# A change to a kernel

A Trainium2 kernel in raw Bass. Each change is traced through the code before it is run; then its result is given, and at the end why.

## The inputs

The reference program's inputs, by name, type and shape:

~~~text
x: float32 [3125, 160]
src: int32 [103125]
dst: int32 [103125]
edge_attr_4: float32 [103125, 4]
edge_attr_64: float32 [103125, 64]
node_vec1: float32 [3125, 1]
L0_gnn_lin1_ws: float32 [64, 64]
L0_gnn_lin1_wv: float32 [32, 32]
L0_gnn_fc_w1: float32 [64, 64]
L0_gnn_fc_w2: float32 [64, 224]
L0_gnn_sc_ws: float32 [64, 96]
L0_gnn_sc_wv: float32 [32, 32]
L0_gnn_lin2_ws: float32 [96, 96]
L0_gnn_lin2_wv: float32 [128, 32]
L1_gnn_W1: float32 [64, 64]
L1_gnn_W2: float32 [32, 64]
L1_gnn_W3: float32 [64, 32]
L1_gnn_W4: float32 [32, 32]
L1_gnn_W5: float32 [32, 32]
L1_gnn_Ws: float32 [64, 64]
L1_gnn_Wv: float32 [32, 32]
~~~

## The kernel

This version passes the check below. Parts that the changes do not touch are left out, as marked.

~~~python
import numpy as np
from contextlib import ExitStack
import concourse.bass as bass
from concourse import mybir
F32 = mybir.dt.float32
I32 = mybir.dt.int32
ALU = mybir.AluOpType
ACT = mybir.ActivationFunctionType
AXX = mybir.AxisListType.X
RMAX = bass.bass_isa.ReduceOp.max
P = 128
N = 3125
E = 103125
NT = -(-N // P)
NPAD = NT * P
S_CH, V_CH = 64, 32
VC = 3 * V_CH
D = S_CH + VC
W_N = 2 * S_CH + 3 * V_CH
S_OUT = 96
PRE = S_OUT + VC
TILES = 7
CHUNKS = ((0, 4), (4, 7))
GROUP = TILES * P
UNROLL = 4
GROUPS = -(-E // GROUP)
ITERS = GROUPS // UNROLL
assert GROUPS == ITERS * UNROLL
E_PAD = GROUPS * GROUP
REAL = -(-E // P) - (GROUPS - 1) * TILES
# ... lines 31 to 33 left out
PAIR = UNROLL // HALVES
WIN = 32
ACC_W = NPAD + WIN
# ... lines 37 to 41 left out
SUM_N = (D, D)
PLANES = tuple(n // WIN for n in SUM_N)
S_ALL, V_ALL = S_OUT + S_CH, 2 * VC
assert S_OUT == VC
ROWS = (S_OUT, D // 2)
# ... lines 47 to 55 stand in the diff
assert LEAD == PERIOD - 1
ROW_TILES = (1, 2)
PARTS = (48, 48, 32)
SHARES = ((0, 12, 12, 12) + (12,) * 4 + (12, 12, 12, 8), (12,) * 8 + (12, 12, 8, 0))
AT_ONCE = 8
assert all(sum(n) == P for n in (PARTS, *SHARES))
LOAD_CHECK = "a transfer with a computed address is checked against the table's end"
def build(nc, x, node_vec, src_idx, src_rows0, src_rows1, src_by_row, node_id, dst_idx, edge_sh, edge_feat, ident, iota, lin_sc, lin_sc_scale,
          fc1, fc2, big0, big0_scale, l1_pair, l1_pair_scale, l1_out, l1_out_scale, out):
    table = [nc.dram_tensor(f"node_table_{l}", (NPAD, D), F32, kind="Internal").ap() for l in range(2)]
# ... lines 66 to 69 left out
    with ctx:
        def sb(name, shape, dt=F32):
            return ctx.enter_context(nc.sbuf_tensor(name, shape, dt))
        def ps(name, shape):
# ... lines 74 to 82 stand in the diff
        a_col = sb("a_col", [P, NT])
        src = sb("src", [P, GROUPS * TILES], I32)
        dst = sb("dst", [P, GROUPS * TILES], I32)
        rel = sb("rel", [P, GROUPS * TILES])
        sh = sb("sh", [P, GROUPS * TILES, 4])
        feat = sb("feat", [P, HALVES, PAIR * HID])
        first = sb("first", [P, GROUPS])
        least = sb("least", [P, 2, GROUPS])
        both = sb("both", [P, 2, GROUPS])
        span = sb("span", [1, GROUPS])
        place = sb("place", [1, GROUPS])
        place_i = sb("place_i", [1, GROUPS], I32)
        turns_f = sb("turns_f", [1, 1])
        turns_i = sb("turns_i", [1, 3], I32)
        zero = sb("zero", [P, 1])
        pool_sb = sb("pool_sb", [P, 2])
        eps_col = sb("eps_col", [P, 1])
        warm = sb("warm", [P, 1])
        ident_sb = sb("ident_sb", [P, P])
# ... lines 102 to 108 stand in the diff
        wout_k = sb("wout_k", [P, 2, D])
        pair = sb("pair", [P, 2 * PLANES[1], P])
        pair_k = sb("pair_k", [P, 2 * PLANES[1], P])
# ... lines 112 to 114 left out
        big1_sb = sb("big1_sb", [P, PLANES[1], D])
        stats = sb("stats", [P, NT, 6])
        mean_var = sb("mean_var", [P, NT, 2])
        rstd = sb("rstd", [P, NT])
        shift = sb("shift", [P, NT])
        sig = sb("sig", [P, 4, S_OUT])
        val = sb("val", [P, 4, D])
        g = sb("g", [P, UNROLL * TILES + 2, D])
        sel = sb("sel", [P, 2, TILES, 4 * WIN])
        turned_all = sb("turned", [P, UNROLL, PLANES[0], WIN])
        lin_sb = sb("lin_sb", [S_OUT, 2, UNROLL * WIN])
# ... lines 126 to 133 stand in the diff
        hid_ps = ps("hid_ps", [P, HID])
        sums = ps("sums", [P, 2, 512])
        mixed = ps("mixed", [P, 512])
        hot = mixed[:, 0:TILES * WIN].rearrange("p (t n) -> p t n", n=WIN)
        steps = mixed[:, TILES * WIN:(TILES + 1) * WIN]
        wanted = mixed[:, 512 - P:512]
        BANKS = 4
        CHUNK_N = [slice(c, min(c + 512, NPAD)) for c in range(0, NPAD, 512)]
        batches = [range(b, b + BATCH) for b in range(0, NT, BATCH)]
        x_in = [sem(f"x_in{b}") for b in range(len(batches))]
# ... lines 144 to 169 left out
        rows_out = sem("rows_out")
# ... lines 171 to 185 left out
        stats1_step = sem("stats1_step")
        var1_step = sem("var1_step")
        root1_done = sem("root1_done")
# ... lines 189 to 194 stand in the diff
        comp_done = sem("comp_done")
        comp_copied = sem("comp_copied")
        node1_done = sem("node1_done")
# ... lines 198 to 208 stand in the diff
            for t in tiles:
                last = nc.vector.bn_stats(stats[:, t, :], X[:, t, :])
            last.then_inc(stats_done, 1)
            dve.wait_ge(stats_done, n + 1)
            for t in tiles:
                last = nc.vector.bn_aggr(mean_var[:, t, :], stats[:, t, :])
            last.then_inc(var_done, 1)
        def root(act, tiles, n, var_done, root_done):
            at = slice(tiles[0], tiles[-1] + 1)
            act.wait_ge(var_done, n + 1)
            nc.scalar.activation(rstd[:, at], mean_var[:, at, 1], ACT.Sqrt, bias=eps_col[:, 0:1]).then_inc(root_done, 1)
        def invert(dve, tiles, n, root_done, half_done, ready):
            at = slice(tiles[0], tiles[-1] + 1)
            dve.wait_ge(root_done, n + 1)
            nc.vector.reciprocal(rstd[:, at], rstd[:, at]).then_inc(half_done, 1)
            dve.wait_ge(half_done, n + 1)
            nc.vector.scalar_tensor_tensor(out=shift[:, at], in0=mean_var[:, at, 0], scalar=-1.0, in1=rstd[:, at],
                                           op0=ALU.mult, op1=ALU.mult).then_inc(ready, 1)
        def normalise(t, ready):
            nc.scalar.activation(H[:, t, :], X[:, t, :], ACT.Relu, scale=rstd[:, t:t + 1], bias=shift[:, t:t + 1]).then_inc(ready, 1)
# ... lines 229 to 235 left out
        def sync_head(sp):
            sp.dma_start(X[:, 0:BATCH, :], x_v[:, 0:BATCH, :]).then_inc(x_in[0], 16)
            sp.dma_start(dst[:], dst_idx).then_inc(dst_in, 16)
            for b, tiles in enumerate(batches[1:], 1):
                sp.dma_start(X[:, tiles[0]:tiles[-1] + 1, :], x_v[:, tiles[0]:tiles[-1] + 1, :]).then_inc(x_in[b], 16)
# ... lines 241 to 247 left out
            for b, tiles in enumerate(batches):
                at = slice(tiles[0], tiles[-1] + 1)
                sp.wait_ge(rows_ready, tiles[-1] + 1)
                sp.dma_start(table_v[0][:, at, :], H[:, at, :]).then_inc(rows_out, 16)
# ... lines 252 to 259 left out
        def gpsimd_head(pool):
            nc.gpsimd.memset(acc0[:, :, NPAD:ACC_W], 0.0).then_inc(pad_clear, 1)
# ... lines 262 to 294 left out
        def vector_head(dve):
            then = Steps(dve, setup_step)
            by_group = dst[:].rearrange("p (g t) -> p g t", t=TILES)
            def rows(tiles):
                for t in tiles:
                    dve.wait_ge(lin_done, t + 1)
                    nc.vector.tensor_scalar(H[:, t, :], banks[:, t % BANKS, 0:D], a_col[:, t:t + 1], None,
                                            ALU.mult).then_inc(rows_ready, 1)
# ... lines 303 to 310 left out
            nc.vector.tensor_tensor(lin[:], lin[:], lin_k[:], ALU.mult).then_inc(lin_ready, 1)
# ... lines 312 to 338 left out
            nc.vector.tensor_scalar(turns_i[:, 2:3], turns_i[:, 1:2], 1.0, None, ALU.add).then_inc(turns_set, 1)
# ... lines 340 to 345 left out
        def windows(then):
            wide = [P, GROUPS, TILES]
# ... lines 348 to 352 left out
        def vector_self(dve):
            for j, at in enumerate(CHUNK_N):
                dve.wait_ge(sc_done[1], j + 1)
                nc.vector.tensor_copy(acc0[:, 1, at], sums[0:S_OUT, 1, 0:at.stop - at.start]).then_inc(sc_ready[1], 1)
            dve.wait_ge(big0_in, 32)
            nc.vector.tensor_tensor(big0_sb[:], big0_sb[:], big0_k, ALU.mult).then_inc(big0_ready, 1)
# ... lines 359 to 361 left out
        def scalar_self(act):
            for j, at in enumerate(CHUNK_N):
                act.wait_ge(sc_done[0], j + 1)
                nc.scalar.activation(acc0[:, 0, at], sums[0:S_OUT, 0, 0:at.stop - at.start], ACT.Copy).then_inc(sc_ready[0], 1)
            act.wait_ge(sc_done[1], len(CHUNK_N))
            nc.scalar.activation(acc[1][:, 0, :], zero[0:ROWS[1], :].to_broadcast([ROWS[1], ACC_W]), ACT.Copy).then_inc(acc1_clear, 1)
# ... lines 368 to 376 left out
        def tensor_head(pe):
            pe.wait_ge(lin_ready, 1)
            for t in range(NT + 1):
                if t < NT:
# ... lines 381 to 384 left out
                    nc.tensor.transpose(sums[:, t % 2, P:2 * P], H[:, t, D - P:D], ident_sb[:]).then_inc(hT_turned, 1)
                if t >= 1:
# ... lines 387 to 390 left out
                    for c, (of, cols) in enumerate(((slice(S_OUT, S_ALL), slice(0, S_CH)),
                                                    (slice(S_ALL, S_ALL + VC), slice(S_CH, D)))):
                        last = nc.tensor.matmul(banks[:, u % BANKS, cols], hT[:, c, u * P:(u + 1) * P], lin[:, of],
                                                start=True, stop=True)
                    last.then_inc(lin_done, 1)
            pe.wait_ge(turns_set, 1)
            pe.wait_ge(rows_ready, NT)
# ... lines 398 to 400 left out
        def edge_layer(layer):
            L = f"l{layer}_"
            own_weights = layer == 0
# ... lines 404 to 407 left out
            gathered = [sem(L + f"gathered{u}") for u in range(UNROLL)]
# ... lines 409 to 421 left out
            named_read = sem(L + "named_read")
            row_landed = [sem(L + f"row_landed{i}") for i in range(2)]
# ... lines 424 to 437 stand in the diff
            def passes(eng):
                total = eng.value_load(turns_i[0:1, 2:3], min_val=1, max_val=-(-N // WIN))
                return eng.Fori(0, total)
            def pass_over(eng, r):
                end = eng.snap(GROUPS * r + GROUPS)
                eng.wait_ge(acc_done, end)
                eng.sem_inc(pass_left, 1)
            def stages(eng, r, stage, last):
                q = eng.snap(ITERS * r)
                e = eng.snap(PERIODS * r + 0) - 1
                for it in range(LEAD):
                    f = eng.snap(q + it)
                    for o in range(UNROLL):
                        stage(f, it, o, UNROLL * it + o, it - LEAD, e, -1)
                with eng.Fori(0, PERIODS - 1) as k:
                    e = eng.snap(PERIODS * r + k)
                    for p in range(PERIOD):
                        it = eng.snap(PERIOD * k + (LEAD + p))
                        f = eng.snap(q + it)
# ... lines 457 to 469 left out
            def by_row_at(p, u, j):
                return j == TILES - 1 and u == UNROLL - 1 and 0 <= p < ROW_TILES[layer]
            def load_by_row(eng, i, k):
                eng.dma_start(by_row[i][:], src_by_row[bass.ds((PERIODS + 1) * i + k, 1), :]).then_inc(by_row_in[layer][i], 16)
            def fetch_rows(eng, which, i, a, b):
                to = slot(i, UNROLL - 1, TILES - 1)
                for c in range(a, b, AT_ONCE):
# ... lines 477 to 479 left out
                    for k, node in zip(range(c, d), nodes):
                        eng.dma_start(g[k:k + 1, to, :], table[layer][bass.ds(node, 1), :]).then_inc(row_landed[i], 16)
            def begin_rows(eng, i, f, e, again):
                if again:
                    eng.wait_ge(prod_done if own_weights else agg_done, eng.snap((2 if own_weights else 1) * UNROLL * f))
                eng.wait_ge(by_row_in[layer][i], eng.snap(16 * e + 16))
                eng.sem_inc(pass_left, 1)
            def sync(sp):
                if not own_weights:
                    load_named(sp, layer, 0)
# ... lines 490 to 496 stand in the diff
                        sync_turn(sp, sp.snap(q + part), part, part, e, 0)
                    with sp.Fori(1, PERIODS) as k:
                        e = sp.snap(PERIODS * r + k)
                        for part in range(PERIOD):
                            it = sp.snap(PERIOD * k + part)
# ... lines 502 to 508 stand in the diff
                    end = sp.snap(16 * f + 32)
                    if own_weights:
                        for h in range(HALVES):
                            sp.wait_ge(feat_in[h], end)
                    sp.wait_ge(named_in[layer], end)
                    rows_end(sp, 0, r)
            def rows_end(eng, i, r):
                eng.wait_ge(by_row_in[layer][i], eng.snap(16 * PERIODS * r + 16 * (PERIODS + 1)))
                eng.sem_inc(pass_left, 1)
            def sync_turn(sp, f, it, part, e, k):
                a, b = sum(PARTS[:part]), sum(PARTS[:part + 1])
                some = a + (b - a) // 4
# ... lines 521 to 527 stand in the diff
                if part == PERIOD - 1:
                    load_by_row(sp, 0, k + 1)
            def more_feat(sp, f, it, h):
                if own_weights:
                    used = sp.snap(UNROLL * f + (h + 1) * PAIR)
                    sp.wait_ge(hid_done, used)
                    if isinstance(it, int):
# ... lines 535 to 542 stand in the diff
                def gather(f, it, u):
                    if it:
                        used = pool.snap((2 if own_weights else 1) * (UNROLL * f + (u + 1 - UNROLL)))
# ... lines 546 to 561 stand in the diff
                        for u in range(UNROLL):
                            gather(f, it, u)
                    if own_weights:
                        nc.gpsimd.tensor_tensor(pool_sb[:, 1:2], pool_sb[:, 0:1], pool_sb[:, 0:1], ALU.add)
                    pass_over(pool, r)
            def scalar(act):
                def silu(f, o, s):
                    act.wait_ge(hid_done, UNROLL * f + (o + 1))
                    if s is None or s >= 2:
                        act.wait_ge(w_done, 2 * UNROLL * f + (2 * o - 2))
                    nc.scalar.activation(hid[:, o % 2, :], hid_ps[:], ACT.Silu,
                                         scale=float(S_CH) ** -0.5).then_inc(silu_done, 1)
# ... lines 574 to 582 stand in the diff
                            act.wait_ge(prod_done, 2 * UNROLL * f + 2 * free)
                        else:
                            act.wait_ge(agg_done, UNROLL * f + free)
                    nc.scalar.activation(g[:, slot(-1, u, TILES - 1), :], found_at[:, i, 0:D], ACT.Copy).then_inc(found_copied, 1)
                def row_part(f, it, o, s, p, e, k):
                    if ROW_TILES[layer] < 2 or o >= UNROLL or p < -1 or (p == PERIOD - 1 and s is not None):
                        return
                    part = (p + 1) % PERIOD
                    tile = e if part else e + 1
                    n = part * UNROLL + o
                    shares = SHARES[layer]
                    a, b = sum(shares[:n]), sum(shares[:n + 1])
# ... lines 595 to 598 left out
                        load_by_row(act, 1, k + 1)
                def stage(f, it, o, s, p, e, k):
                    if own_weights:
# ... lines 602 to 614 stand in the diff
                        if s is None or s + 1 < GROUPS:
                            silu(f, o + 1, None if s is None else s + 1)
                    if o % UNROLL == own_weights and (s is None or s >= UNROLL):
                        copy(f, 1 if o >= UNROLL else 0)
                    row_part(f, it, o, s, p, e, k)
                if ROW_TILES[layer] == 2:
                    load_by_row(act, 1, 0)
                with passes(act) as r:
                    stages(act, r, stage, GROUPS + 2)
                    if ROW_TILES[layer] == 2:
                        rows_end(act, 1, r)
            def vector(dve):
                def select(f, it, o, s):
                    if s is None or s >= 2:
# ... lines 629 to 631 left out
                    n = tiles_of(s)
                    at = bass.ds(UNROLL * TILES * it + TILES * o, n)
                    nc.vector.tensor_tensor(hot[:, 0:n, :], steps.unsqueeze(1).to_broadcast([P, n, WIN]),
                                            rel[:, at].unsqueeze(2).to_broadcast([P, n, WIN]),
                                            ALU.is_equal).then_inc(hot_done, 1)
                    dve.wait_ge(hot_done, UNROLL * f + (o + 1))
                    nc.vector.tensor_tensor(sel[:, o % 2, 0:n, :].rearrange("p t (k n) -> p t k n", k=4),
# ... lines 639 to 665 stand in the diff
                    b = min(b, tiles_of(s))
                    n = b - a
                    w = w_ps[:, h, 0:n, :]
# ... lines 669 to 674 left out
                    def scalars(at, h):
                        return nc.vector.tensor_tensor(blocks(at), w[:, :, h * S_CH:(h + 1) * S_CH].rearrange("p t (m c) -> p t m c", m=2),
                                                       rows[:, :, 0:S_CH].rearrange("p t (m c) -> p t m c", m=2), ALU.mult)
                    def vectors(at, j, i):
                        m = len(at)
                        nc.vector.tensor_tensor(
                            blocks(at),
                            w[:, :, 2 * S_CH + j * V_CH:2 * S_CH + (j + 1) * V_CH].unsqueeze(2).to_broadcast([P, n, m, V_CH]),
# ... lines 683 to 690 left out
                    scalars(AT_W2, 1).then_inc(prod_done, 1 if tiles_of(s) == TILES else 2)
# ... lines 692 to 697 left out
                def accumulate(f, it, some, end):
                    at = it if end else it - 1
                    bases = [dve.value_load(place_i[0:1, bass.ds(UNROLL * at + o, 1)], min_val=0, max_val=NPAD) for o in some]
                    for o, base in zip(some, bases):
# ... lines 702 to 705 left out
                        to = acc[layer][:, :, bass.ds(base, WIN)]
                        nc.vector.tensor_tensor(to, to, lin_out[:, :, o * WIN:(o + 1) * WIN], ALU.add).then_inc(acc_done, 1)
# ... lines 708 to 724 stand in the diff
                    if s is None or 1 <= s <= GROUPS:
                        turn(f, o - 1, None if s is None else s - 1)
# ... lines 727 to 729 left out
                    elif o >= 2 and (s is None or s >= UNROLL):
                        accumulate(f, it, range(2 * (o - 2), 2 * (o - 2) + 2), 0)
                with passes(dve) as r:
                    stages(dve, r, stage, GROUPS + 2)
# ... lines 734 to 737 left out
            def tensor(pe):
# ... lines 739 to 746 left out
                def edge_weights(f, o, h, s):
                    if h == 0:
                        pe.wait_ge(silu_done, UNROLL * f + (o + 1))
                    if s is None or s >= 1:
                        pe.wait_ge(prod_done, 2 * UNROLL * f + (2 * o + h - 1))
                    a, b = CHUNKS[h]
                    for j in range(2):
                        for part, k in ((TOP, 0), (LOW, 1)):
                            if 2 * h + j < len(part) and part[2 * h + j] < tiles_of(s):
                                at = slice(k * S_CH, (k + 1) * S_CH)
                                last = nc.tensor.matmul(w_ps[:, h, part[2 * h + j] - a, 0:W_N],
                                                        hid[at, o % 2, (2 * h + j) * P:(2 * h + j + 1) * P], fc2_sb[at, :],
                                                        tile_position=(k * S_CH, 0), start=True, stop=True)
                    last.then_inc(w_done, 1 if tiles_of(s) == TILES else 2)
                def aggregate(f, o, s, p, e):
                    n = tiles_of(s)
# ... lines 763 to 780 stand in the diff
                        if own_weights:
                            for k in range(4):
                                c, step = PLANE_AT[k]
                                at = slice(k * WIN, (k + 1) * WIN)
                                row = prod[:, o % 2, j, c * WIN:c * WIN + step * width]
                                row = row.rearrange("p (m s n) -> p m s n", s=step, n=WIN)[:, :, 0, :]
                                last = nc.tensor.matmul(sums[at, o % 2, 0:width].rearrange("p (m n) -> p m n", n=WIN),
                                                        sel[:, o % 2, j, at], row,
                                                        tile_position=(0, k * WIN), **first_last)
                        else:
# ... lines 791 to 802 stand in the diff
                    pe.wait_ge(turn_done, UNROLL * f + UNROLL * end)
                    for r in range(2):
                        of = PLANES_OF[layer][r]
                        for m in of:
                            last = nc.tensor.matmul(lin_ps[:, r, :].rearrange("p (u n) -> p u n", n=WIN),
                                                    big[:, m, r * rows_of:(r + 1) * rows_of], turned_all[:, :, m, :],
                                                    start=(m == of[0]), stop=(m == of[-1]))
                    last.then_inc(lin2_done, 1)
                def stage(f, it, o, s, p, e, k):
# ... lines 812 to 822 stand in the diff
                        if s is None or s < GROUPS:
                            edge_weights(f, o, 0, s)
                            if tiles_of(s) == TILES:
                                edge_weights(f, o, 1, s)
                        if s is None or s + 1 < GROUPS:
                            hidden(f, o + 1, None if s is None else s + 1)
                        if s == UNROLL - 1:
                            pe.wait_ge(big0_ready, 1)
                        if s is None or 1 <= s <= GROUPS:
                            aggregate(f, o - 1, before, p, e)
                    else:
                        if s is None or s < GROUPS:
                            aggregate(f, o, s, p, e)
                    if o % UNROLL == own_weights and (s is None or s >= UNROLL):
                        lin2(f, 1 if o >= UNROLL else 0)
                with passes(pe) as r:
                    stages(pe, r, stage, GROUPS + 2)
# ... lines 840 to 843 left out
        def tensor_mid(pe):
            for t in range(NT):
                if t >= BANKS:
                    pe.wait_ge(val_ready, t - BANKS + 1)
                for r in range(2):
                    last = nc.tensor.transpose(banks[:, t % BANKS, r * S_OUT:(r + 1) * S_OUT], acc0[:, r, t * P:(t + 1) * P],
                                               ident_sb[0:S_OUT, 0:S_OUT])
                last.then_inc(node0_done, 1)
            pe.wait_ge(val_ready, NT)
            pe.wait_ge(weights_ready, 1)
            for m in range(PLANES[1]):
                if m >= BANKS:
                    pe.wait_ge(comp_copied, m - BANKS + 1)
                for c in range(2):
                    last = nc.tensor.matmul(banks[:, m % BANKS, 0:D], pair[:, 2 * m + c, :], wout[:, c, :],
                                            start=(c == 0), stop=(c == 1))
                last.then_inc(comp_done, 1)
            pe.wait_ge(comp_copied, PLANES[1])
        def scalar_mid(act):
            def gate(t):
                act.wait_ge(node0_done, t + 1)
                if t >= BANKS:
# ... lines 866 to 890 stand in the diff
        def vector_mid(dve):
            n = 0
            for t in range(NT + 2):
                if t < NT:
# ... lines 895 to 899 left out
                    nc.vector.scalar_tensor_tensor(out=val[:, t % BANKS, 0:S_CH], in0=pre[:, 0:S_CH],
                                                   scalar=a_col[:, t:t + 1], in1=sig[:, t % BANKS, 0:S_CH],
                                                   op0=ALU.mult, op1=ALU.mult)
                    nc.vector.scalar_tensor_tensor(
                        out=val[:, t % BANKS, S_CH:D].rearrange("p (c i) -> p c i", i=3),
                        in0=pre[:, S_OUT:PRE].rearrange("p (c i) -> p c i", i=3), scalar=a_col[:, t:t + 1],
                        in1=sig[:, t % BANKS, S_CH:S_OUT].unsqueeze(2).to_broadcast([P, V_CH, 3]),
                        op0=ALU.mult, op1=ALU.mult).then_inc(val_ready, 1)
                u = t - 2
                if u >= 0:
                    dve.wait_ge(x_ready, u + 1)
                    last = nc.vector.bn_stats(stats[:, u, :], X[:, u, :])
                    if u == parts[n][-1]:
                        last.then_inc(stats1_step, 1)
                        dve.wait_ge(stats1_step, n + 1)
                        for v in parts[n]:
# ... lines 916 to 941 stand in the diff
                if b >= BANKS:
                    pe.wait_ge(y_ready, b - BANKS + 1)
                for t in tiles:
                    for r in range(2):
                        c = (t - tiles[0]) * D + r * ROWS[1]
                        last = nc.tensor.transpose(banks[:, b % BANKS, c:c + ROWS[1]], acc[1][:, r, t * P:(t + 1) * P],
                                                   ident_sb[0:ROWS[1], 0:ROWS[1]])
                last.then_inc(node1_done, 1)
        def vector_tail(dve):
            dve.wait_ge(added, 1)
            for b, tiles in enumerate(thirds):
                at = slice(tiles[0], tiles[-1] + 1)
                dve.wait_ge(node1_done, b + 1)
                got = banks[:, b % BANKS, 0:len(tiles) * D].rearrange("p (t c) -> p t c", c=D)
                nc.vector.scalar_tensor_tensor(out=X[:, at, :], in0=got, scalar=0.0, in1=X[:, at, :],
                                               op0=ALU.max, op1=ALU.add).then_inc(y_ready, 1)
        def store(eng, half):
            for b, tiles in enumerate(thirds):
                if b % 2 == half:
                    at = slice(tiles[0], tiles[-1] + 1)
                    eng.wait_ge(y_ready, b + 1)
                    eng.dma_start(out_v[:, at, :], X[:, at, :]).then_inc(y_out, 16)
        first_layer, second_layer = edge_layer(0), edge_layer(1)
        with nc.Block() as block:
# ... lines 966 to 974 left out
            def _(pool):
                gpsimd_head(pool)
                pool.wait_ge(src_in, 16)
                pool.sem_inc(src_seen, 1)
# ... lines 979 to 1005 left out
def _layer0_planes(ws, wv, sign):
    full = np.zeros((4, BLOCKS, WIN, PRE), np.float32)
    def put(k, at, half, to, weights):
        full[k, at[half], :, to] = weights
# ... lines 1010 to 1012 left out
    for i in range(3):
        a, b, own = (i + 1) % 3, (i + 2) % 3, slice(S_OUT + i, PRE, 3)
# ... lines 1015 to 1048 left out
    to = np.zeros((P, S_ALL + V_ALL), np.float32)
# ... lines 1050 to 1067 left out
def kernel(x, src, dst, edge_attr_4, edge_attr_64, node_vec1, L0_gnn_lin1_ws, L0_gnn_lin1_wv, L0_gnn_fc_w1,
# ... lines 1069 to 1073 left out
    def pad(v, n, mode="constant"):
# ... lines 1075 to 1078 left out
    by_tile = pad(edge_attr_64, E_PAD).reshape(GROUPS, TILES, P, S_CH).transpose(0, 3, 1, 2)
    feat = np.zeros((GROUPS, 2, S_CH, len(TOP), P), np.float32)
    feat[:, 0] = by_tile[:, :, TOP]
    feat[:, 1, :, 0:len(LOW)] = by_tile[:, :, LOW]
    feat = feat.reshape(GROUPS // PAIR, PAIR, P, HID).transpose(0, 2, 1, 3).reshape(GROUPS // PAIR, P, PAIR * HID)
# ... lines 1084 to 1087 left out
    fc1 = np.zeros((P, P), np.float32)
    fc2 = np.zeros((P, W_N), np.float32)
# ... lines 1090 to 1093 left out
    k_v = 64.0 ** -0.5 * 16.0 ** -0.5 * 128.0 ** -0.5
    ks = np.concatenate([_ones(k_s, 64, 96), _ones(k_s * 3.0 ** -0.5, 32, 96)])
    kv = np.concatenate([_ones(k_v, 96, 32), _ones(k_v * 2.0 ** -0.5, 32, 32)])
# ... lines 1097 to 1103 stand in the diff
        "x": pad(x, NPAD),
        "node_vec": np.ascontiguousarray(pad(node_vec1, NPAD).reshape(NT, P).T),
        "src_idx": by_edge(e_src),
        "src_rows0": picked_rows(0),
        "src_rows1": picked_rows(1),
        "src_by_row": np.ascontiguousarray(by_row),
        "node_id": np.arange(NPAD, dtype=np.float32).reshape(NT, P).T.copy(),
        "dst_idx": by_edge(e_dst),
        "edge_sh": by_edge(e_sh),
        "edge_feat": np.ascontiguousarray(feat),
        "ident": np.eye(P, dtype=np.float32),
        "iota": np.tile(np.arange(WIN, dtype=np.float32), (P, 1)),
# ... lines 1116 to 1134 left out
~~~

## The check

Each version is built for the chip and then run in the instruction-level simulator with its race detector on. The run must end, and the outputs must be finite and agree with the reference within bounds. A version can fail by a data race, a semaphore race, a deadlock, NaN or inf, wrong values, a read of memory that it has not written, or a refusal by the build. The simulator fills memory that was never written with NaN and refuses most reads of bytes that still belong to an earlier tile. The race detector takes semaphore waits and drains, with what follows from them, as order. Queue order serves between TensorE's matmuls and transposes, except in the row-tile case below; on another engine it does not order a compute instruction's write after an earlier compute instruction's read, whatever the distance. It also counts as data races, when nothing orders them, two engines on one PSUM bank and 32-partition quadrant, reads included; two matmuls from different row tiles of one tiling mode into one bank and quadrant; and two Pool instructions in which different Q7 cores both read or both write the same 16 partitions, the cores being counted from each operand's start partition. A wait on an engine's compute instruction covers its earlier compute instructions. Most reads of SBUF or PSUM bytes last written under another tensor's name are refused, padding included.

## Change 1, to the kernel above

~~~diff
--- before.py
+++ after.py
@@ -47,9 +47,13 @@
 PLANES_OF = (((1, 3, 4), tuple(range(PLANES[0]))), (tuple(range(PLANES[1])),) * 2)
 BATCH = 5
 ROOT_AT = (4, 10, 14)
-ROOTS = (0, 11, 21, NT)
+ROOTS = (0, 18, NT)
+BY_ACT = 11
+PIECES = (0, 6, BY_ACT, 18, NT)
 THIRD = 3
 PICKED = ((2,), (0, 2))
+MORE_AT = ((), (0,1))
+PICK_ROWS = ((2,), (0, 1, 2))
 PERIOD = 3
 LEAD = ITERS % PERIOD
 PERIODS = ITERS // PERIOD
@@ -74,9 +78,10 @@
             return ctx.enter_context(nc.psum_tensor(name, shape, F32))
         def sem(name):
             return ctx.enter_context(nc.semaphore(name))
-        acc0 = sb("acc0", [ROWS[0], 2, ACC_W])
+        acc0_all = sb("acc0", [P, 2, ACC_W])
+        acc0 = acc0_all[0:ROWS[0], :, :]
         acc1 = sb("acc1", [P, 2, ACC_W])
-        acc = (acc0[:], acc1[0:ROWS[1], :, :])
+        acc = (acc0, acc1[0:ROWS[1], :, :])
         hT = acc1[:, :, 0:NPAD]
         X = sb("X", [P, NT, D])
         H = sb("H", [P, NT, D])
@@ -102,7 +107,7 @@
         iota_sb = sb("iota_sb", [P, WIN])
         node_id_sb = sb("node_id_sb", [P, NT])
         by_row = [sb(f"by_row{i}", [1, P], I32) for i in range(2)]
-        named = sb("named", [P, max(map(len, PICKED)), P], I32)
+        named = sb("named", [P, max(map(len, PICK_ROWS)), P], I32)
         lin = sb("lin", [P, S_ALL + V_ALL])
         lin_k = sb("lin_k", [P, S_ALL + V_ALL])
         wout = sb("wout", [P, 2, D])
@@ -126,8 +131,9 @@
         work = sb("work", [P, 2 * HID + 2 * TILES * MSG])
         hid = work[:, 0:2 * HID].rearrange("p (b c) -> p b c", b=2)
         prod = work[:, 2 * HID:].rearrange("p (b t c) -> p b t c", b=2, t=TILES)
-        match = (acc1[:, 1:2, 0:NPAD].rearrange("p b (t e) -> p b t e", e=P),
-                 work[:, 0:2 * NPAD].rearrange("p (b t e) -> p b t e", b=2, e=P))
+        by_tile = lambda row: row.rearrange("p (t e) -> p t e", e=P)
+        match = ((by_tile(acc1[:, 1, 0:NPAD]),),
+                 (by_tile(work[:, 0:NPAD]), by_tile(work[:, NPAD:2 * NPAD]), by_tile(acc0_all[:, 0, 0:NPAD])))
         big0_k = prod[:, 0, :, :].rearrange("p t c -> p (t c)")[:, 0:PLANES[0] * PRE].rearrange("p (m c) -> p m c", c=PRE)
         w_ps = ps("w_ps", [P, 2, 4, 256])
         banks = w_ps[:].rearrange("p h t c -> p (h t c)").rearrange("p (b c) -> p b c", c=512)
@@ -189,6 +195,8 @@
         norm1_step = sem("norm1_step")
         norm1_ready = sem("norm1_ready")
         h1_ready = sem("h1_ready")
+        h1_by_dve = sem("h1_by_dve")
+        scaled = sem("scaled")
         rows1_out = sem("rows1_out")
         added = sem("added")
         weights_ready = sem("weights_ready")
@@ -198,11 +206,12 @@
         y_ready = sem("y_ready")
         y_out = sem("y_out")
         parts = [range(a, b) for a, b in zip(ROOTS, ROOTS[1:])]
+        pieces = [range(a, b) for a, b in zip(PIECES, PIECES[1:])]
         thirds = [range(t, min(t + THIRD, NT)) for t in range(0, NT, THIRD)]
         def load_feat(sp, chunk, h):
             sp.dma_start(feat[:, h, :], edge_feat[bass.ds(chunk, 1), :, :].rearrange("a p c -> (a p) c")).then_inc(feat_in[h], 16)
         def load_named(sp, layer, it):
-            n = len(PICKED[layer])
+            n = len(PICK_ROWS[layer])
             sp.dma_start(named[:, 0:n, :].rearrange("p u e -> p (u e)"),
                          (src_rows0, src_rows1)[layer][bass.ds(it, 1), :].to_broadcast([P, n * P])).then_inc(named_in[layer], 16)
         def spread(dve, tiles, n, stats_done, var_done):
@@ -424,14 +433,24 @@
             match_done = sem(L + "match_done")
             found = sem(L + "found")
             found_copied = sem(L + "found_copied")
-            picked = PICKED[layer]
-            picks = len(picked)
-            by_pool = [TILES - (u in picked) for u in range(UNROLL)]
-            def pick_after(o, s, ahead):
-                u = (o + ahead) % UNROLL
-                if not own_weights and u in picked and (s is None or s + ahead < GROUPS):
-                    return picked.index(u), (o + ahead) // UNROLL
+            more_at, pick_rows = MORE_AT[layer], PICK_ROWS[layer]
+            def picks_of(p):
+                return pick_rows if p in more_at else PICKED[layer]
+            def picks_before(f, p, e):
+                n = len(more_at)
+                return len(PICKED[layer]) * f + (n * e + (n if p < 0 else sum(m < p for m in more_at)) if n else 0)
+            def pick_number(f, p, e, i, nxt=0):
+                if nxt:
+                    f, p, e = f + 1, (p + 1 if p != PERIOD - 1 else 0), (e + 1 if p in (-1, PERIOD - 1) else e)
+                return picks_before(f, p, e) + i
+            def pick_after(o, s, p, ahead):
+                u, nxt = (o + ahead) % UNROLL, (o + ahead) // UNROLL
+                then = picks_of((p + 1) % PERIOD if nxt and p >= -1 else p)
+                if not own_weights and u in then and (s is None or s + ahead < GROUPS):
+                    return then.index(u), nxt
                 return None
+            def fetched(p, s, u):
+                return u in picks_of(p) and not (own_weights and s is not None and s >= GROUPS - UNROLL)
             found_at = sums[:, 0:1, 256:512] if own_weights else banks
             def tiles_of(s):
                 return REAL if s == GROUPS - 1 else TILES
@@ -490,7 +509,7 @@
                 load_by_row(sp, 0, 0)
                 with passes(sp) as r:
                     q = sp.snap(ITERS * r)
-                    sp.wait_ge((rows_out, rows1_out)[layer], 16 * (len(batches), len(parts))[layer])
+                    sp.wait_ge((rows_out, rows1_out)[layer], 16 * (len(batches), len(pieces))[layer])
                     sp.sem_inc(pass_left, 1)
                     e = sp.snap(PERIODS * r)
                     for part in range(PERIOD):
@@ -502,7 +521,7 @@
                             sync_turn(sp, sp.snap(q + it), it, part, e, k)
                     for it in range(PERIOD * PERIODS, ITERS):
                         f = sp.snap(q + it)
-                        more_rows(sp, f, it)
+                        more_rows(sp, f, it, it - (ITERS - PERIOD), sp.snap(PERIODS * r + (PERIODS - 1)))
                         for h in range(HALVES):
                             more_feat(sp, f, it, h)
                     pass_over(sp, r)
@@ -521,7 +540,7 @@
                 if part == 0:
                     begin_rows(sp, 0, f, e, not isinstance(k, int))
                 fetch_rows(sp, mybir.EngineType.SP, 0, a, some)
-                more_rows(sp, f, it)
+                more_rows(sp, f, it, (part - LEAD) % PERIOD, e if part == PERIOD - 1 else e - 1)
                 more_feat(sp, f, it, 0)
                 fetch_rows(sp, mybir.EngineType.SP, 0, some, b)
                 more_feat(sp, f, it, 1)
@@ -535,8 +554,8 @@
                         load_feat(sp, (HALVES * it + HALVES + h) % (HALVES * ITERS), h)
                     else:
                         load_feat(sp, sp.snap(HALVES * it + (HALVES + h)), h)
-            def more_rows(sp, f, it):
-                used = sp.snap(picks * f + picks)
+            def more_rows(sp, f, it, p, e):
+                used = sp.snap(pick_number(f, p, e, 0, 1))
                 sp.wait_ge(named_read, used)
                 load_named(sp, layer, (it + 1) % ITERS if isinstance(it, int) else sp.snap(it + 1))
             def gpsimd(pool):
@@ -546,16 +565,16 @@
                         pool.wait_ge(prod_done if own_weights else agg_done, used)
                         pool.sem_inc(gather_begun, 1)
                     p = (it - LEAD) % PERIOD if it >= LEAD else -1
-                    tiles = min(tiles_of(UNROLL * it + u), by_pool[u] - by_row_at(p, u, TILES - 1))
+                    tiles = min(tiles_of(UNROLL * it + u), TILES - fetched(p, UNROLL * it + u, u) - by_row_at(p, u, TILES - 1))
                     for j in range(tiles):
                         at = TILES * (UNROLL * it + u) + j
                         nc.gpsimd.indirect_dma_start(
                             out=g[:, slot(p, u, j), :], out_offset=None, in_=table[layer],
                             in_offset=bass.IndirectOffsetOnAxis(ap=src[:, at:at + 1], axis=0),
-                        ).then_inc(gathered[u], 16 * (1 if j < tiles - 1 else by_pool[u] - tiles + 1))
+                        ).then_inc(gathered[u], 16 * (1 if j < tiles - 1 else TILES - tiles + 1))
                 with passes(pool) as r:
                     q = pool.snap(ITERS * r)
-                    pool.wait_ge((rows_out, rows1_out)[layer], 16 * (len(batches), len(parts))[layer])
+                    pool.wait_ge((rows_out, rows1_out)[layer], 16 * (len(batches), len(pieces))[layer])
                     pool.sem_inc(gather_begun, 1)
                     for it in range(ITERS):
                         f = pool.snap(q + it)
@@ -574,9 +593,8 @@
                 def copy(f, end):
                     act.wait_ge(lin2_done, f + end)
                     nc.scalar.activation(lin_out, lin_ps, ACT.Copy).then_inc(lin2_copied, 1)
-                def put(f, i, nxt, first):
-                    u = picked[i]
-                    act.wait_ge(found, picks * f + (picks * nxt + i + 1))
+                def put(f, p, e, u, i, nxt, first):
+                    act.wait_ge(found, pick_number(f, p, e, i, nxt) + 1)
                     if not first:
                         free = UNROLL * nxt + u + 1 - UNROLL
                         if own_weights:
@@ -602,13 +620,16 @@
                         if s == GROUPS - 1:
                             nc.scalar.activation(acc[1][:, 1, :], zero[0:ROWS[1], :].to_broadcast([ROWS[1], ACC_W]),
                                                  ACT.Copy).then_inc(acc1_clear, 1)
-                        if o == 1 and (s is None or s < GROUPS):
-                            put(f, 0, 0, s == 1)
+                        if o == 1:
+                            if fetched(p, s, 2):
+                                put(f, p, e, 2, 0, 0, s == 1)
+                            else:
+                                act.sem_inc(found_copied, 1)
                     else:
                         if s == 0:
-                            put(f, 0, 0, True)
-                        if pick_after(o, s, 1):
-                            put(f, *pick_after(o, s, 1), s is not None and s + 1 < UNROLL)
+                            put(f, p, e, 0, 0, 0, True)
+                        if pick_after(o, s, p, 1):
+                            put(f, p, e, (o + 1) % UNROLL, *pick_after(o, s, p, 1), s is not None and s + 1 < UNROLL)
                     if own_weights:
                         if s == 0:
                             silu(f, 0, 0)
@@ -639,27 +660,28 @@
                                             hot[:, 0:n, :].unsqueeze(2).to_broadcast([P, n, 4, WIN]),
                                             sh[:, at, :].unsqueeze(3).to_broadcast([P, n, 4, WIN]),
                                             ALU.mult).then_inc(sel_done, 1)
-                def compare(f, i, nxt, fresh):
+                def compare(f, p, e, u, i, nxt, fresh):
+                    m = pick_number(f, p, e, i, nxt)
                     if i == 0:
                         dve.wait_ge(named_in[layer], 16 * f + (16 * nxt + 16))
                     if i or not fresh:
-                        dve.wait_ge(match_done, picks * f + (picks * nxt + i))
-                    nc.vector.tensor_copy(wanted, named[:, i, :]).then_inc(named_read, 1)
-                    dve.wait_ge(named_read, picks * f + (picks * nxt + i + 1))
+                        dve.wait_ge(match_done, m)
+                    nc.vector.tensor_copy(wanted, named[:, pick_rows.index(u), :]).then_inc(named_read, 1)
+                    dve.wait_ge(named_read, m + 1)
                     if not fresh:
-                        dve.wait_ge(found, picks * f + (picks * nxt + i + 1 - picks))
+                        dve.wait_ge(found, m if own_weights else m - 1)
                     wide = [P, NT, P]
-                    nc.vector.tensor_tensor(match[layer][:, i, :, :], wanted.unsqueeze(1).to_broadcast(wide),
+                    nc.vector.tensor_tensor(match[layer][i], wanted.unsqueeze(1).to_broadcast(wide),
                                             node_id_sb[:].unsqueeze(2).to_broadcast(wide),
                                             ALU.is_equal).then_inc(match_done, 1)
                 def products(f, o, h, s, p, e):
                     u = o % UNROLL
                     dve.wait_ge(w_done, 2 * UNROLL * f + (2 * o + h + 1))
                     if h == 0:
-                        ours = 16 * by_pool[u]
+                        ours = 16 * TILES
                         dve.wait_ge(gathered[u], ours * f + ours * (o // UNROLL + 1))
-                    elif u in picked:
-                        dve.wait_ge(found_copied, picks * f + (picked.index(u) + 1))
+                    elif fetched(p, s, u):
+                        dve.wait_ge(found_copied, pick_number(f, p, e, picks_of(p).index(u)) + 1)
                     elif by_row_at(p, u, TILES - 1):
                         dve.wait_ge(row_landed[p], 16 * P * e + 16 * P)
                     a, b = CHUNKS[h]
@@ -708,17 +730,21 @@
                 def stage(f, it, o, s, p, e, k):
                     if s == 0:
                         dve.wait_ge(node_id_in, 16)
-                        compare(f, 0, 0, True)
+                        compare(f, p, e, PICKED[layer][0], 0, 0, True)
                     if s is None or s < GROUPS:
                         select(f, it, o, s)
-                        if pick_after(o, s, 2):
-                            compare(f, *pick_after(o, s, 2), s is not None and s + 2 < UNROLL)
+                        if pick_after(o, s, p, 2):
+                            compare(f, p, e, (o + 2) % UNROLL, *pick_after(o, s, p, 2), s is not None and s + 2 < UNROLL)
                         if own_weights:
                             products(f, o, 0, s, p, e)
                             if tiles_of(s) == TILES:
                                 products(f, o, 1, s, p, e)
                             if o == UNROLL - 1 and s != GROUPS - 1:
-                                compare(f, 0, 1, False)
+                                if s == GROUPS - 1 - UNROLL:
+                                    dve.sem_inc(named_read, 1)
+                                    dve.sem_inc(match_done, 1)
+                                else:
+                                    compare(f, p, e, 2, 0, 1, False)
                     if s == GROUPS:
                         nc.vector.tensor_scalar(rel[:], rel[:], float(WIN), None, ALU.subtract)
                         nc.vector.tensor_scalar(place[:], place[:], float(WIN), float(NPAD), ALU.add, ALU.min)
@@ -763,18 +789,18 @@
                     pe.wait_ge(sel_done, UNROLL * f + (o + 1))
                     if s is None or s >= 2:
                         pe.wait_ge(turn_done, UNROLL * f + (o - 1))
-                    if own_weights and o == 0:
+                    if own_weights and o == 0 and fetched(p, s, 2):
                         pe.wait_ge(found_copied, f + 1)
                     if o % UNROLL == 1 and (s is None or s >= UNROLL):
                         pe.wait_ge(lin2_copied, f)
                     if not own_weights:
-                        ours = 16 * by_pool[o % UNROLL]
+                        ours = 16 * TILES
                         pe.wait_ge(gathered[o % UNROLL], ours * f + ours * (o // UNROLL + 1))
                     for j in range(n):
                         if not own_weights and by_row_at(p, o % UNROLL, j):
                             pe.wait_ge(row_landed[p], 16 * P * e + 16 * P)
-                        if not own_weights and j == by_pool[o % UNROLL]:
-                            pe.wait_ge(found_copied, picks * f + (picked.index(o % UNROLL) + 1))
+                        if not own_weights and j == TILES - 1 and fetched(p, s, o % UNROLL):
+                            pe.wait_ge(found_copied, pick_number(f, p, e, picks_of(p).index(o % UNROLL)) + 1)
                         if own_weights and j in (a for a, b in CHUNKS):
                             pe.wait_ge(prod_done, 2 * UNROLL * f + (2 * o + (1 if j else 0) + 1))
                         first_last = dict(start=(j == 0), stop=(j == n - 1))
@@ -791,12 +817,12 @@
                             last = nc.tensor.matmul(sums[:, o % 2, 0:D], sel[:, o % 2, j, :],
                                                     g[:, slot(p, o % UNROLL, j), :], **first_last)
                     last.then_inc(agg_done, 1)
-                def find(f, i, nxt, first=False):
+                def find(f, p, e, i, nxt, first=False):
                     if own_weights and not first:
                         pe.wait_ge(turn_done, UNROLL * f - 1)
-                    pe.wait_ge(match_done, picks * f + (picks * nxt + i + 1))
+                    pe.wait_ge(match_done, pick_number(f, p, e, i, nxt) + 1)
                     for t in range(NT):
-                        last = nc.tensor.matmul(found_at[:, i, 0:D], match[layer][:, i, t, :], H[:, t, :],
+                        last = nc.tensor.matmul(found_at[:, i, 0:D], match[layer][i][:, t, :], H[:, t, :],
                                                 start=(t == 0), stop=(t == NT - 1))
                     last.then_inc(found, 1)
                 def lin2(f, end):
@@ -812,11 +838,14 @@
                     before = None if s is None else s - 1
                     if not own_weights:
                         if s == 0:
-                            find(f, 0, 0)
-                        if pick_after(o, s, 1):
-                            find(f, *pick_after(o, s, 1))
-                    elif o == 1 and (s is None or s < GROUPS):
-                        find(f, 0, 0, s == 1)
+                            find(f, p, e, 0, 0)
+                        if pick_after(o, s, p, 1):
+                            find(f, p, e, *pick_after(o, s, p, 1))
+                    elif o == 1:
+                        if fetched(p, s, 2):
+                            find(f, p, e, 0, 0, s == 1)
+                        else:
+                            pe.sem_inc(found, 1)
                     if own_weights:
                         if s == 0:
                             hidden(f, 0, 0)
@@ -866,25 +895,14 @@
                     act.wait_ge(val_ready, t - BANKS + 1)
                 nc.scalar.activation(sig[:, t % BANKS, :], banks[:, t % BANKS, 0:S_OUT], ACT.Sigmoid,
                                      scale=a_col[:, t:t + 1]).then_inc(sig_ready, 1)
-            def finish(n):
-                act.wait_ge(norm1_ready, n + 1)
-                for u in parts[n]:
-                    normalise(u, h1_ready)
             nc.scalar.activation(warm[:], zero[:], ACT.Sigmoid)
             for t in range(NT):
                 gate(t)
-                if t == parts[0][-1] + 4:
-                    root(act, parts[0], 0, var1_step, root1_done)
-                    act.wait_ge(norm1_ready, 1)
-                u = t - (parts[0][-1] + 4)
-                if 0 <= u < len(parts[0]):
-                    normalise(u, h1_ready)
-            for u in range(max(0, NT - (parts[0][-1] + 4)), len(parts[0])):
+            root(act, parts[0], 0, var1_step, root1_done)
+            act.wait_ge(norm1_ready, 1)
+            root(act, parts[1], 1, var1_step, root1_done)
+            for u in range(BY_ACT):
                 normalise(u, h1_ready)
-            root(act, parts[1], 1, var1_step, root1_done)
-            finish(1)
-            root(act, parts[2], 2, var1_step, root1_done)
-            finish(2)
             for m in range(PLANES[1]):
                 act.wait_ge(comp_done, m + 1)
                 nc.scalar.activation(big1_sb[:, m, :], banks[:, m % BANKS, 0:D], ACT.Copy).then_inc(comp_copied, 1)
@@ -916,26 +934,36 @@
                             last = nc.vector.bn_aggr(mean_var[:, v, :], stats[:, v, :])
                         last.then_inc(var1_step, 1)
                         n += 1
-                if t == parts[0][-1] + 4:
-                    invert(dve, parts[0], 0, root1_done, norm1_step, norm1_ready)
-            invert(dve, parts[1], 1, root1_done, norm1_step, norm1_ready)
-            invert(dve, parts[2], 2, root1_done, norm1_step, norm1_ready)
+            for n, tiles in enumerate(parts):
+                invert(dve, tiles, n, root1_done, norm1_step, norm1_ready)
+                dve.wait_ge(norm1_ready, n + 1)
+                own = range(max(tiles[0], BY_ACT), tiles[-1] + 1)
+                for u in own:
+                    last = nc.vector.tensor_scalar(H[:, u, :], X[:, u, :], rstd[:, u:u + 1], shift[:, u:u + 1], ALU.mult, ALU.add)
+                last.then_inc(scaled, 1)
+                dve.wait_ge(scaled, n + 1)
+                at = slice(own[0], own[-1] + 1)
+                nc.vector.tensor_scalar(H[:, at, :], H[:, at, :], 0.0, None, ALU.max).then_inc(h1_by_dve, 1)
             dve.wait_ge(acc1_clear, 2)
             then = Steps(dve, edge_set)
             windows(then)
             dve.wait_ge(pair_in, 64)
             nc.vector.tensor_tensor(pair[:], pair[:], pair_k[:], ALU.mult)
             nc.vector.tensor_tensor(wout[:], wout[:], wout_k[:], ALU.mult).then_inc(weights_ready, 1)
-            dve.wait_ge(h1_ready, NT)
+            dve.wait_ge(h1_ready, BY_ACT)
+            dve.wait_ge(h1_by_dve, len(parts))
             nc.vector.tensor_tensor(X[:], X[:], H[:], ALU.add).then_inc(added, 1)
         def gpsimd_mid(pool):
             for t in range(NT):
                 pool.wait_ge(val_ready, t + 1)
                 nc.gpsimd.tensor_tensor(X[:, t, :], X[:, t, :], val[:, t % BANKS, :], ALU.add).then_inc(x_ready, 1)
         def sync_mid(sp):
-            for tiles in parts:
+            for n, tiles in enumerate(pieces):
                 at = slice(tiles[0], tiles[-1] + 1)
-                sp.wait_ge(h1_ready, tiles[-1] + 1)
+                if tiles[0] < BY_ACT:
+                    sp.wait_ge(h1_ready, tiles[-1] + 1)
+                else:
+                    sp.wait_ge(h1_by_dve, n - len(pieces) + len(parts) + 1)
                 sp.dma_start(table_v[1][:, at, :], H[:, at, :]).then_inc(rows1_out, 16)
         def tensor_tail(pe):
             for b, tiles in enumerate(thirds):
@@ -1097,7 +1125,7 @@
     c0, c1 = (S_CH + V_CH) ** -0.5, (3.0 / (S_CH + 2 * V_CH)) ** 0.5
     inv3, inv6 = 3.0 ** -0.5, 6.0 ** -0.5
     by_turn = e_src.reshape(ITERS, UNROLL, TILES, P)[:, :, TILES - 1, :]
-    picked_rows = lambda layer: np.ascontiguousarray(by_turn[:, PICKED[layer], :].reshape(ITERS, -1))
+    picked_rows = lambda layer: np.ascontiguousarray(by_turn[:, PICK_ROWS[layer], :].reshape(ITERS, -1))
     by_turn_last = e_src.reshape(ITERS, UNROLL, TILES, P)[:, UNROLL - 1, TILES - 1, :]
     by_row = np.concatenate([by_turn_last[[LEAD + i + PERIOD * (k % PERIODS) for k in range(PERIODS + 1)]] for i in range(2)])
     arrays = {
~~~

### Trace

1. Hunks, in the diff's order.
 - `ROOTS` has two parts (0–17, 18–24). `PIECES` has four (0–5, 6–10, 11–17, 18–24). `MORE_AT` and `PICK_ROWS` are new.
 - `acc0_all` has 128 partitions, with `acc0` as a view.
 - `named` is 3 rows deep.
 - `match` becomes tuples, and layer 1 gains a third slot in `acc0_all[:, 0, 0:NPAD]`.
 - `h1_by_dve` and `scaled` are new semaphores.
 - Pick numbering is rewritten, with `fetched` added. It reaches `more_rows`, `gather`, `put`, `compare`, `products`, `aggregate` and `find`.
 - Layer 0's last iteration skips its pick and uses bare `sem_inc`.
 - The mid phase splits normalisation between ACT (tiles 0–10) and DVE (11–24).
 - `sync_mid` stores four pieces, and the host uses `PICK_ROWS`.

2. Constants: NT=25, NPAD=3200, GROUPS=116, ITERS=29, LEAD=2, PERIODS=9, REAL=806−805=1.

3. Space: `acc0` widens in partitions, which are reserved on all 128 anyway. `named` grows by 512 bytes per partition. The total cannot be formed from the printed lines.

4. Pick numbers, layer 1, r=0. Lead f=0, e=−1: 0+(−2+2)=0; f=1: 2. Then f=2, p=0, e=0: 4; f=3, p=1: 6+1=7; f=4, p=2: 8+2=10; f=5, p=0, e=1: 10+2=12. Sizes 2,2,3,3,2 agree. In SP's tail, it=27 has p=1, e=8, so the next number is 56+16+2=74. That equals 2·28 plus 18 extras. In `sync_turn`, part 0 with k=0 gives p=1, e=−1, next p=2: 2−2+2=2, also right.

5. Layer-1 slots: are three match buffers reused too early? `compare` waits `found` at m−1, so picks 0..m−2 are finished. The previous user of slot i is at least two picks back because each iteration has at least two. `wanted` is protected by `match_done` at m. `found_at` is `banks[:, i]`, i≤2 of four banks. Its previous copy is covered by the earlier aggregate's `found_copied` wait on PE. `acc0_all` is read last by `tensor_mid`, and DVE follows that through ACT's `node0_done` wait and `sig`/`val`. It is written on all 128 partitions by the comparison before `find` reads it.

6. Gather counts: with u=1 fetched, tiles=6 and the last transfer adds 16·2, total 112, matching `ours = 16 * TILES`. The last group has one tile and adds 16·7=112. An unfetched u=2 in layer 0's final iteration makes seven transfers, total 112, and `products` at h=0 waits for all of them.

7. Mid phase. ACT runs all gates, waits `var1_step` 1, then `norm1_ready` 1, then `var1_step` 2. DVE produces both statistics steps inside its loop before `invert`, so no cycle appears. DVE's `tensor_scalar` follows `dve.wait_ge(norm1_ready, n + 1)`, and the in-place max follows `scaled`. Pieces 2 and 3 wait `h1_by_dve` at 2−4+2+1=1 and at 2. `added` waits 11 and 2. Pointer scalars and operands are in SBUF, which is legal for the Vector engine.

8. Layer 0 final skip, semaphore counts. The initial compare plus those for f=0..26 give 28. At s=111 (f=27, o=3) the two `dve.sem_inc` lines bring `named_read` and `match_done` to 29. `found` and `found_copied` are raised to 29 by PE and ACT. Could the bare increments overtake a real one? DVE's products at s=110 waited `found_copied` 28, which follows `found` 28 and `match_done` 28. The counts are sound.

9. Which waits left with the skipped compare? At f=27, nxt=1 the old path ran `dve.wait_ge(named_in[layer], 16 * f + (16 * nxt + 16))`, that is 432+32=464=16·29, before it raised `named_read` to 29. The new branch raises `named_read` with no wait on `named_in`.

10. Who depends on that? SP's `more_rows`: `sp.wait_ge(named_read, used)` then `load_named`. The initial load brings `named_in` to 16. f=0 waits 1 and brings it to 32. A middle trip, f=13, waits 14; that increment follows DVE's wait for 16·14, so the old load has landed. f=27 waits 28 and issues the load that will make 464. f=28 waits 29 and issues the load of row (28+1)%29=0, to 480. Both write `named[:, 0:1, :]` across all partitions.

11. Does another line order those two writes? Between them SP runs `more_feat(27, 0)` and `(27, 1)`, which wait `hid_done` 110 and 112. Those come from PE's hidden work, which reads the features. Feature loads have another semaphore, and those issued at f=27 feed s≥112, after the increment at s=111. SP waits `named_in` only at the pass's end, for 16·28+32=480, after both are issued. DVE's next `named_in` wait is in a later pass.

12. Can the common SP queue order them? The Trainium skill, in "DMA: Bandwidth & Descriptors", states that two DMAs through one engine and queue are not ordered in their writes, and that the completion semaphore is the ordering available. Thus the load for iteration 28 may still be writing `named` when the load for row 0 starts, as far as any wait shows. A later pass could even compare stale row names. The final 480 does wait for both, so the end count itself is exact.

13. Is the branch reached? Layer 0 executes s=111 in every pass. The tail loop `range(PERIOD * PERIODS, ITERS)` gives it=27 and 28 and calls `more_rows` for each, so it is met on every run.

14. Forecast: numbering, layer-1 slots and the split normalisation close. What stays open is the write after write on `named` at the end of layer 0, where a wait for `named_in` 464 vanished with the skipped compare. It is a missing order rather than a hang, so a data race is the expected first failure. The remaining doubt is whether the detector separates two transfers on one queue.

Verdict before the run: it fails with a data race (chance of passing: 17 in 100).

### Result

The version failed with a data race.

~~~text
RaceCondition: Single-core race (core 0)
WRITE(named) without proper synchronization with prior op WRITE(named) that updates named_in0 to 464, but this WRITE only waited on named_in0 >= 448. Both are SDMA packets (numbered per (queue, engine) ring, over the whole run, in the order their producers registered them): prior is packets on HWDGE queue of SP (qSPDynamicHW) engines 0,1,2,3,4,5,6,7,8,9,10,11,12,13,14,15 (#1268 on engine 0); current is packets on HWDGE queue of SP (qSPDynamicHW) engines 0,1,2,3,4,5,6,7,8,9,10,11,12,13,14,15 (#1271 on engine 0): same ring (engine 0), but no packet from #1268 up to (not including) #1271 carries  [cut]
Prior Instruction I-2119 :  SP DMACopy wait:S[l0_named_read]>=R[SP_tmp_2116] out=[dt.int32@named_set:[[384, 128], [1, 128]]] in=[dt.int32@src_rows0_dram_set+3584:[[0, 128], [1, 128]]] queue=qSPDynamicHW mode=Copy oob_is_err=True cce_op=AluOpType.bypass single_packet=False ant_dge_precooked=True  update:S[named_in0]+=16
Current Instruction I-2135 :  SP DMACopy wait:S[l0_named_read]>=R[SP_tmp_2132] out=[dt.int32@named_set:[[384, 128], [1, 128]]] in=[dt.int32@src_rows0_dram_set:[[0, 128], [1, 128]]] queue=qSPDynamicHW mode=Copy oob_is_err=True cce_op=AluOpType.bypass single_packet=False ant_dge_precooked=True  update:S[named_in0]+=16
~~~

## Trying a fix

Steps 9 to 12 found this fault. I-2119 is the `named` load that raises `named_in0` to 464; I-2135 loads row 0 over it, proven only to 448, after the bare `named_read` increment. That increment needs the 464 wait before it. The message is cut after "carries".

~~~diff
--- before.py
+++ after.py
@@ -742,4 +742,5 @@
                             if o == UNROLL - 1 and s != GROUPS - 1:
                                 if s == GROUPS - 1 - UNROLL:
+                                    dve.wait_ge(named_in[layer], 16 * f + 32)
                                     dve.sem_inc(named_read, 1)
                                     dve.sem_inc(match_done, 1)
~~~

At f=27 the added wait asks for 464, so `named_read` reaches 29 only after that load landed, and SP issues the row 0 load later. The awaited load needs only `named_read` 28, already given, so no cycle appears. Counts and space stay unchanged. The other bare increments follow waits that cover the real ones. The doubt is a second fault hidden behind this one, in the layer-1 slots or the mid phase. Chance of passing: 84 in 100.

The patched version passed the check.

The run confirms that the restored wait for 464 removes the race and that no second fault stops the check; the patched version was not run on a chip. The patch cures the fault. It keeps the whole change, the skipped comparison included, and puts back only the DVE wait that the comparison made; the last two `named` loads can then no longer overlap. The printed lines show no other bare increment that releases a reload. The layer-1 slots and the mid phase were not tested alone.

## Why change 1 failed

A shared ring does not order a later DMA's write after an earlier DMA's write; a wait for the first one's full completion count, ahead of the issue of the second, does. The Trainium skill's DMA page says that data descriptors carry no barrier, and a later one may finish its write first. Before the change, DVE's `compare(f, 0, 1, False)` carried that landing to SP. On a chip row 28 could remain in `named`; layer 0 reads it again only if another pass runs, which `turns_i` sets, so harm is unclear (not run).

The trace in hindsight. The forecast was right. Step 9 decided it, naming the lost wait, and step 10 followed it to the loads of rows 28 and 0. Pick numbers 74 and 12 and the totals of 112 hold on a recount. Step 11's `hid_done` 110 and 112 rest on `HALVES`, which is left out; the finding does not need them. The result settles step 14's doubt: the shared queue does not order the two writes. The patched version's pass showed no fault in the new match slots or the split normalisation.

To carry over. When a change replaces a consumer's work by a bare semaphore increment, list the waits that the work made before that increment, and check whether a DMA that refills the same buffer relied on one of them.
